# A change to a kernel

A Trainium2 kernel in raw Bass. Each change is traced through the code before it is run; then its result is given, and at the end why.

## The inputs

From the reference program:

~~~python
kernel_name = 'mk_xattn_ffn_d1_seqx_r8_259e78'
~~~

The reference program's inputs, by name, type and shape:

~~~text
x: float32 [4, 512, 128]
ctx_1024: float32 [4, 32, 128]
L0_xattn_Wq: float32 [128, 128]
L0_xattn_Wkv: float32 [128, 256]
L0_xattn_Wout: float32 [128, 128]
L0_xattn_bout: float32 [128]
L0_ffn_slot_query: float32 [1, 16, 128]
L0_ffn_d_Wq: float32 [128, 128]
L0_ffn_d_Wk: float32 [128, 128]
L0_ffn_d_Wv: float32 [128, 128]
L0_ffn_d_Wo: float32 [128, 128]
L0_ffn_d_bq: float32 [128]
L0_ffn_d_bk: float32 [128]
L0_ffn_d_bv: float32 [128]
L0_ffn_d_bo: float32 [128]
L0_ffn_c_Wq: float32 [128, 128]
L0_ffn_c_Wk: float32 [128, 128]
L0_ffn_c_Wv: float32 [128, 128]
L0_ffn_c_Wo: float32 [128, 128]
L0_ffn_c_bq: float32 [128]
L0_ffn_c_bk: float32 [128]
L0_ffn_c_bv: float32 [128]
L0_ffn_c_bo: float32 [128]
L0_ffn_e_ln_g: float32 [16, 128]
L0_ffn_e_ln_b: float32 [16, 128]
L0_ffn_e_W1: float32 [16, 128, 512]
L0_ffn_e_b1: float32 [16, 512]
L0_ffn_e_Wg: float32 [16, 128, 512]
L0_ffn_e_bg: float32 [16, 512]
L0_ffn_e_W2: float32 [16, 512, 128]
L0_ffn_e_b2: float32 [16, 128]
~~~

## The kernel

This version passes the check below. Parts that the changes do not touch are left out, as marked.

~~~python
from contextlib import ExitStack
import concourse.bass as bass
from concourse import mybir
F32 = mybir.dt.float32
BF16 = mybir.dt.bfloat16
ALU = mybir.AluOpType
ACT = mybir.ActivationFunctionType
AX = mybir.AxisListType
P = 128
B = 4
T = 512
NT = T // P
D = 128
H = 16
DH = D // H
MEM = 32
KEYS = MEM + T
S = 16
F = 512
FC = F // P
EPS = 1e-5
SCALE = DH ** -0.5
BIG = -1.0e30
HG = 4
NGB = H // HG
NGROUPS = B * NGB
LEAD = 2
TICKS = 14
UNITS = 11
Q_TERMS = [0, 0, 1, 1, 2, 0]
K_TERMS = [0, 1, 0, 1, 0, 2]
SHIFT_ROW = 2 * DH * len(Q_TERMS)
SLOTS = NGROUPS + 2
A_STATS, A_RSTD, A_NORM, A_T, A_Q, A_SPLITQ, A_K, A_SPLITK, A_V, A_VM = 0, 2, 4, 6, 8, 9, 10, 11, 25, 26
SLOT_QUERY_SLOT, SLOT_QUERY_TICK = 1, 6
SHIFT_TICK = 2
(P_TOK, P_ATT, P_OUT, P_STATS, P_RSTD, P_NORM, P_T, P_KD, P_VD, P_SD, P_QC, P_PT, P_PV, P_SUM) = (
    0, 4, 5, 6, 7, 8, 9, 10, 11, 12, 14, 15, 17, 19)
def projection_step(slot, tick):
    b = (slot + 1) // NGB + 1
    return (b, (slot + 1) % NGB * TICKS + tick) if slot >= -1 and b < B else (None, -1)
def finish_step(slot, tick):
    at = slot - NGB - 1
    return (at // NGB, at % NGB * TICKS + tick) if at >= 0 and at // NGB < B - 1 else (None, -1)
PROJ_USES = {A_T: "xnT", A_Q: "q", A_K: "k", A_V: "v", A_VM: "vmem"}
def count_uses():
    first = ["ctxT", "kmem"] + [(0, n) for n in PROJ_USES.values()]
    second = []
    for slot in range(-LEAD, SLOTS):
        for tick in range(TICKS):
            if tick == SHIFT_TICK and -LEAD <= slot - 1 and slot - 1 + LEAD < NGROUPS:
                first.append(("shift", slot - 1 + LEAD))
            if (slot, tick) == (SLOT_QUERY_SLOT, SLOT_QUERY_TICK):
                first += ["slotT", "slotq"]
            b, n = projection_step(slot, tick)
            if n in PROJ_USES:
                first.append((b, PROJ_USES[n]))
            b, n = finish_step(slot, tick)
            second += finish_uses(b, n)
    for n in range(P_SUM + 1):
        second += finish_uses(B - 1, n)
    return {n: i for i, n in enumerate(first)}, {n: i for i, n in enumerate(second)}
def finish_uses(b, n):
    if P_TOK <= n < P_TOK + NT:
        return [(b, "tok", n - P_TOK)]
    if n in (P_PT, P_PT + 1):
        return [(b, "pT", n - P_PT)]
    if n in (P_PV, P_PV + 1):
        return [(b, "pv", n - P_PV)]
    if n in (P_SD, P_SD + 1):
        return [(b, "sd", n - P_SD)]
    one = {P_ATT: "att", P_OUT: "out", P_T: "xn2T", P_QC: "qc", P_KD: "kd", P_VD: "vd", P_SUM: "sum"}
    return [(b, one[n])] if n in one else []
AREA0, AREA1 = count_uses()
CAUSAL_MADE = 6
CONSTS_MADE = CAUSAL_MADE + 7 + P // S
def program(nc, i, out):
    with ExitStack() as ctx:
        def sb(name, shape, dt=F32):
            return ctx.enter_context(nc.sbuf_tensor(name, shape, dt))
        def ps(name, shape, dt=F32):
            return ctx.enter_context(nc.psum_tensor(name, shape, dt))
        def sem(name):
            return ctx.enter_context(nc.semaphore(name))
# ... lines 85 to 129 left out
        qp = sb("qp", [P, 3, T], BF16)
        kp = sb("kp", [P, 3, KEYS], BF16)
        kmem = sb("kmem", [P, 3, B * MEM], BF16)
        res = sb("res", [P, T])
        resk = sb("resk", [P, T])
# ... lines 135 to 139 left out
        tailmax = [sb(f"tailmax{n}", [P, 2, 2]) for n in range(2)]
# ... lines 141 to 151 left out
        vd = sb("vd", [P, NT, D])
# ... lines 153 to 157 left out
        pd = sb("pd", [P, 2, T])
        pdT = sb("pdT", [P, 2, T])
# ... lines 160 to 221 left out
        NQ_DMA = [16 * (len(Q_TERMS) + (b >= 2)) for b in range(B)]
        ROWS_DMA = 16 * 6
        LATE_DMA = 16 * 12
        NK_DMA = 16 * (2 * len(K_TERMS))
        def wait_area(eng, sem_drained, n):
            if n:
                eng.wait_ge(sem_drained, n)
        def unit_of_scores(group, k):
            if k < 2:
                return 0, [2 * k, 2 * k + 1]
            return (k - 2) // 4 + 1, [(k - 2) % 4]
        def scores_cols(tile):
            return min(MEM + P * (tile + 1), 512)
        finish_banks = [area1, *score_bank, *scoreT_bank]
        bank_of, previous, last_in = {}, {}, {}
# ... lines 237 to 292 left out
            def shift_rows(group):
                sp.wait_ge(area0_drained, AREA0[("shift", group)] + 1)
                b, gl = divmod(group, NGB)
                sp.dma_start(q_stack[b % 2][SHIFT_ROW:SHIFT_ROW + 4, 2 * gl:2 * gl + 2, :],
                             shiftT[group % 2][:, :]).then_inc(shift_in[group % 2], 16)
# ... lines 298 to 358 left out
        def _(pool):
# ... lines 360 to 368 left out
            def rstd_of(n, done_stats, v, mvs, r, s_v, s_r):
                pool.wait_ge(done_stats, n + 1)
                nc.gpsimd.tensor_scalar(v, mvs, EPS, None, ALU.add).then_inc(s_v, 1)
                pool.wait_ge(s_v, n + 1)
                nc.gpsimd.tensor_tensor(r, v, mhalf[:, :], ALU.pow).then_inc(s_r, 1)
            def cut(n, parts, left, s_stacked):
                pool.wait_ge(res_done, n + 1)
                if s_stacked is not None:
                    pool.wait_ge(s_stacked[0], s_stacked[1])
                nc.gpsimd.tensor_copy(parts[1], left).then_inc(q_second, 1)
                pool.wait_ge(q_second, n + 1)
                nc.gpsimd.tensor_tensor(parts[2], left, parts[1], ALU.subtract).then_inc(q_third, 1)
            def cut_q(b):
                cut(2 * b, (None, qp[:, 1, :], qp[:, 2, :]), res[:, :],
                    (q_stacked[b - 1], NQ_DMA[b - 1]) if b else None)
            def cut_k(b):
                stacked = (k_stacked[b - 1], NK_DMA) if b else None
                cut(2 * b + 1, (None, kp[:, 1, MEM:], kp[:, 2, MEM:]), resk[:, :], stacked)
                pool.wait_ge(kmem_part, 3)
                nc.gpsimd.tensor_copy(kp[:, :, 0:MEM], kmem[:, :, MEM * b:MEM * (b + 1)]).then_inc(mem_copied, 1)
# ... lines 389 to 397 left out
            def add_row(n, b, row, normalised):
                pool.wait_ge(normalised, b + 1)
                xb = x[:, b, :, :]
                nc.gpsimd.tensor_tensor(xb, xb, row[:, :].unsqueeze(1).broadcast_to([P, NT, D]),
                                        ALU.add).then_inc(n, 1)
# ... lines 403 to 432 left out
            for slot in range(-LEAD, SLOTS):
                for tick in range(TICKS):
# ... lines 435 to 439 left out
                    if (slot, tick) == (NGB, 0):
                        pool.wait_ge(rows_in, ROWS_DMA)
                        nc.gpsimd.tensor_tensor(slot_rows[:, :], slot_rows[:, :], dbo_row[:, :],
                                                ALU.add).then_inc(o_pool, 1)
                    b, n = projection_step(slot, tick)
                    if n == A_RSTD:
                        rstd_of(b, stats_done, vare[:, :], mv[:, :, 1], rstd[:, :], vare_done, rstd_done)
                    if n == A_SPLITQ:
                        cut_q(b)
                    if n == A_SPLITK + 2:
                        add_row(x_b, b, bout_row, norm_done)
                    if n == A_SPLITK:
                        cut_k(b)
                    b, n = finish_step(slot, tick)
                    if n == P_RSTD:
                        rstd_of(b, stats2_done, vare2[:, :], mv2[:, :, 1], rstd2[:, :], vare2_done, rstd2_done)
# ... lines 456 to 480 left out
        def _(act):
# ... lines 482 to 492 left out
            def slot_queries():
                act.wait_ge(area0_filled, AREA0["slotT"] + 1)
                nc.scalar.activation(slotsT[:, :], area0[:, 0:S], ACT.Copy).then_inc(area0_drained, 1)
                act.wait_ge(area0_filled, AREA0["slotq"] + 1)
                nc.scalar.activation(qdT[:, :], area0[:, 0:S], ACT.Identity,
                                     bias=db["q"][:, 0:1]).then_inc(area0_drained, 1)
            def project(b, step):
                if step == A_T:
                    act.wait_ge(area0_filled, AREA0[(b, "xnT")] + 1)
                    nc.scalar.activation(xnT[:, :], area0[:, :], ACT.Copy).then_inc(area0_drained, 1)
                if step == A_Q:
                    act.wait_ge(area0_filled, AREA0[(b, "q")] + 1)
                    if b:
                        act.wait_ge(q_stacked[b - 1], NQ_DMA[b - 1])
                    nc.scalar.activation(qp[:, 0, :], area0[:, :], ACT.Copy).then_inc(q_first, 1)
                if step == A_K:
                    act.wait_ge(area0_filled, AREA0[(b, "k")] + 1)
                    if b:
                        act.wait_ge(k_stacked[b - 1], NK_DMA)
                    nc.scalar.activation(kp[:, 0, MEM:], area0[:, :], ACT.Copy).then_inc(k_first, 1)
                if step == A_V:
                    act.wait_ge(area0_filled, AREA0[(b, "v")] + 1)
                    if b < 2:
                        act.wait_ge(consts, (2, 4)[b])
                    if b >= 2:
                        act.wait_ge(pv_done, NGB * (b - 1))
                    nc.scalar.activation(v_aug[b % 2][:, :, :, 0:DH],
                                         area0[:, :].rearrange("p (t h d) -> p t h d", t=NT, d=DH),
                                         ACT.Copy).then_inc(area0_drained, 1)
            def finish(b, n):
                uses = finish_uses(b, n)
                if uses:
                    act_waits, bank = AREA1[uses[0]] + 1, bank_of[uses[0]]
                if n == P_ATT:
                    act.wait_ge(area1_filled, act_waits)
                    nc.scalar.activation(attT[:, :], bank[:, :], ACT.Copy).then_inc(attT_done, 1)
                if n == P_T:
                    act.wait_ge(area1_filled, act_waits)
                    nc.scalar.activation(xn2T[:, :], bank[:, :], ACT.Copy).then_inc(xn2T_done, 1)
                if n == P_QC:
                    act.wait_ge(area1_filled, act_waits)
                    nc.scalar.activation(qcT[:, b, :], bank[:, :], ACT.Identity,
                                         bias=cb["q"][:, 0:1]).then_inc(qc_done, 1)
                if n == P_KD:
                    act.wait_ge(area1_filled, act_waits)
                    nc.scalar.activation(kdT[:, :], bank[:, :], ACT.Identity,
                                         bias=db["k"][:, 0:1]).then_inc(kdT_done, 1)
                if n == P_VD:
                    act.wait_ge(area1_filled, act_waits)
                    nc.scalar.activation(vd[:, :, :].rearrange("p t d -> p (t d)"), bank[:, :],
                                         ACT.Copy).then_inc(vd_done, 1)
                if n in (P_SD, P_SD + 1):
                    c = n - P_SD
                    act.wait_ge(sd_chain, 2 * (2 * b + c + 1))
                    nc.scalar.activation(pd[:, c, :], bank[:, :], ACT.Exp, bias=sd_max[:, c:c + 1], scale=SCALE,
                                         accum_out=sd_sum[:, c:c + 1]).then_inc(sd_exp, 1)
                if n in (P_PT, P_PT + 1):
                    act.wait_ge(area1_filled, act_waits)
                    nc.scalar.activation(pdT[:, n - P_PT, :], bank[:, :], ACT.Copy).then_inc(pdT_done, 1)
            def exp_unit(group, u):
                m = UNITS * group + u
                act.wait_ge(scoreT_ready, m + 1)
                if u == 0 and group >= 2:
                    act.wait_ge(pv_done, group - 1)
                nc.scalar.activation(probs[group % 2][:, u, :], scoreT_bank[m % 2][:, :], ACT.Exp,
                                     scale=SCALE).then_inc(exp_done, 1)
            def copy_oT(group):
                act.wait_ge(pv_done, group + 1)
                b, gl = divmod(group, NGB)
                if b:
                    act.wait_ge(area1_filled, AREA1[(b - 1, "tok", NT - 1)] + 1)
                nc.scalar.activation(oT[:, gl, :], pv_bank[:, :], ACT.Copy).then_inc(oT_copied, 1)
            for step in range(A_VM + 1):
                project(0, step)
            for slot in range(-LEAD, SLOTS):
                for tick in range(TICKS):
                    if 0 <= slot < NGROUPS and tick < UNITS:
                        exp_unit(slot, tick)
                    if (slot, tick) == (SLOT_QUERY_SLOT, SLOT_QUERY_TICK):
                        slot_queries()
                    b, n = projection_step(slot, tick)
                    if b is not None:
                        project(b, n)
                    b, n = finish_step(slot, tick)
                    if b is not None:
                        finish(b, n)
                    if tick == 11 and 1 <= slot <= NGROUPS:
                        copy_oT(slot - 1)
            for n in range(P_SUM + 1):
                finish(B - 1, n)
            act.wait_ge(oh_ready, 2)
            act.wait_ge(hT_zeroed, 1)
            nc.scalar.activation(hT[:, :, 0:B], area1[:, 0:B * S].rearrange("p (b e) -> p e b", b=B),
                                 ACT.Copy).then_inc(hT_copied, 1)
            nc.scalar.activation(o_T[:, :], area1[:, B * S:2 * B * S], ACT.Copy).then_inc(hT_copied, 1)
            def copy_uvT(g):
# ... lines 589 to 609 left out
            def c_exponentiate(pair):
                act.wait_ge(c_shifted, pair + 1)
                nc.scalar.activation(c_exp[pair % 2], c_exp[pair % 2], ACT.Exp, scale=SCALE).then_inc(c_exped, 1)
# ... lines 613 to 623 left out
        def _(pe):
# ... lines 625 to 629 left out
            def use1(name):
                if previous[name] is not None:
                    pe.wait_ge(*read(previous[name]))
# ... lines 633 to 645 left out
            def project(b, step):
                if step in PROJ_USES:
                    use0((b, PROJ_USES[step]))
                if step == A_T:
                    pe.wait_ge(norm_done, b + 1)
                    for t in range(NT):
                        mm = nc.tensor.transpose(area0[:, P * t:P * (t + 1)], xn[:, t, :], ident[:, :])
                    mm.then_inc(area0_filled, 1)
                if step == A_Q:
                    nc.tensor.matmul(area0[:, :], wq_cols[:, :], xnT[:, :], start=True, stop=True).then_inc(area0_filled, 1)
                if step == A_K:
                    nc.tensor.matmul(area0[:, :], wk_cols[:, :], xnT[:, :], start=True, stop=True).then_inc(area0_filled, 1)
                if step == A_V:
                    for t in range(NT):
                        mm = nc.tensor.matmul(area0[:, P * t:P * (t + 1)], xnT[:, P * t:P * (t + 1)], wv,
                                              start=True, stop=True)
                    mm.then_inc(area0_filled, 1)
                if step == A_VM:
                    mem = ctxT[:, b, :, :].rearrange("p j m -> p (j m)")
                    nc.tensor.matmul(area0[:, 0:D], mem, wv, start=True, stop=True).then_inc(area0_filled, 1)
# ... lines 666 to 698 left out
            def shift_rows(group):
                use0(("shift", group))
                pe.wait_ge(max_chain, 3 * (group + 1))
                for t in range(NT):
                    mm = nc.tensor.transpose(shift_bank[0:8, P * t:P * (t + 1)],
                                             shift[group % 2][:, t].rearrange("p g a s -> p (g a s)"), identb[:, :])
                mm.then_inc(area0_filled, 1)
            def scoreT_unit(group, u):
                m = UNITS * group + u
                b, gl = divmod(group, NGB)
                if u == 0:
                    pe.wait_ge(shift_in[group % 2], 16 * (group // 2 + 1))
                if m >= 2:
                    pe.wait_ge(exp_done, m - 1)
                bank = scoreT_bank[m % 2]
                q, keys = q_stack[b % 2], k_stack[b % 2]
                def block_of(h, j, at):
                    return nc.tensor.matmul(bank[:, at:at + T - P * j], keys[:, h, MEM + P * j:MEM + P * (j + 1)],
                                            q[:, h // 2, P * j:T], start=(at == 0), stop=True, skip_group_check=True)
                if u < 4:
                    mm = block_of(HG * gl + u, 0, 0)
                elif u < 8:
                    block_of(HG * gl + u - 4, 1, 0)
                    mm = block_of(HG * gl + u - 4, 3, 384)
                elif u < 10:
                    for r in range(2):
                        mm = block_of(HG * gl + 2 * (u - 8) + r, 2, 256 * r)
                else:
                    for j in range(HG):
                        h = HG * gl + j
                        mm = nc.tensor.matmul(bank[32 * j:32 * j + MEM, :], keys[:, h, 0:MEM], q[:, h // 2, :],
                                              start=True, stop=True)
                mm.then_inc(scoreT_ready, 1)
            def pv_piece(group, piece):
                b, gl = divmod(group, NGB)
                pr, v = probs[group % 2], v_aug[b % 2]
                if piece == 0:
                    pe.wait_ge(exp_done, UNITS * (group + 1))
                    if gl == 0:
                        pe.wait_ge(area0_drained, AREA0[(b, "vmem")] + 1)
                    if group:
                        pe.wait_ge(oT_copied, group)
                    nc.tensor.matmul(pv_bank[:, :], v_mem[b % 2][:, gl, :], pr[:, 10, :], start=True, stop=False,
                                     skip_group_check=True)
                    return
                j = (0, 1, 2, 3)[piece - 1]
                pe.wait_ge(diag_done, 3 * group + (1, 2, 3, 3)[j])
                for hj in range(HG):
                    src = (pr[:, hj, :], pr[:, 4 + hj, 0:384], pr[:, 8 + hj // 2, 256 * (hj % 2):256 * (hj % 2) + 256],
                           pr[:, 4 + hj, 384:512])[j]
                    mm = nc.tensor.matmul(pv_bank[32 * hj:32 * hj + DH + 1, P * j:T], v[:, j, HG * gl + hj, :], src,
                                          start=False, stop=(j == 3), skip_group_check=True)
                if j == 3:
                    mm.then_inc(pv_done, 1)
            def finish(b, n):
                for name in finish_uses(b, n):
                    use1(name)
                    bank = bank_of[name]
                if P_TOK <= n < P_TOK + NT:
                    t = n - P_TOK
                    pe.wait_ge(oT_copied, NGB * (b + 1))
                    for gl in range(NGB):
                        mm = nc.tensor.transpose(bank[:, P * gl:P * (gl + 1)], oT[:, gl, P * t:P * (t + 1)], ident[:, :])
                elif n == P_ATT or n == P_T:
                    if n == P_T:
                        pe.wait_ge(norm2_done, b + 1)
                    else:
                        pe.wait_ge(*read((b, "tok", NT - 1)))
                        if b == 0:
                            pe.wait_ge(slot_w_in, 16 * 4)
                    for t in range(NT):
                        mm = nc.tensor.transpose(bank[:, P * t:P * (t + 1)], att[:, t, :], ident[:, :])
                elif n == P_OUT:
                    pe.wait_ge(attT_done, b + 1)
                    for t in range(NT):
                        mm = nc.tensor.matmul(bank[:, P * t:P * (t + 1)], attT[:, P * t:P * (t + 1)], wout[:, :],
                                              start=True, stop=True)
                elif n == P_QC:
                    pe.wait_ge(xn2T_done, b + 1)
                    mm = nc.tensor.matmul(bank[:, :], cw["q"][:, :], xn2T[:, :], start=True, stop=True)
                elif n == P_KD:
                    pe.wait_ge(xn2T_done, b + 1)
                    pe.wait_ge(late_w_in, LATE_DMA)
                    mm = nc.tensor.matmul(bank[:, :], dw["k"][:, :], xn2T[:, :], start=True, stop=True)
                elif n == P_VD:
                    for t in range(NT):
                        mm = nc.tensor.matmul(bank[:, P * t:P * (t + 1)], xn2T[:, P * t:P * (t + 1)], dw["v"][:, :],
                                              start=True, stop=True)
                elif n in (P_SD, P_SD + 1):
                    c = n - P_SD
                    pe.wait_ge(slotq_done, 1)
                    pe.wait_ge(kdT_done, b + 1)
                    mm = nc.tensor.matmul(bank[:, :], qd_heads[:, 8 * c:8 * c + 8, :].rearrange("p h s -> p (h s)"),
                                          kdT[:, :], start=True, stop=True)
                elif n in (P_PT, P_PT + 1):
                    pe.wait_ge(sd_exp, 2 * b + n - P_PT + 1)
                    for t in range(NT):
                        mm = nc.tensor.transpose(bank[:, P * t:P * (t + 1)], pd[:, n - P_PT, P * t:P * (t + 1)],
                                                 ident[:, :])
                elif n in (P_PV, P_PV + 1):
                    pe.wait_ge(pdT_done, 2 * b + n - P_PV + 1)
                    pe.wait_ge(vd_done, b + 1)
                    for t in range(NT):
                        mm = nc.tensor.matmul(bank[:, 0:D], pdT[:, n - P_PV, P * t:P * (t + 1)], vd[:, t, :],
                                              start=(t == 0), stop=(t == NT - 1))
                elif n == P_SUM:
                    pe.wait_ge(od_done, 2 * b + 2)
                    pe.wait_ge(pool_const, CONSTS_MADE)
                    for c in range(2):
                        mm = nc.tensor.matmul(bank[:, 0:S], od[:, c, :], slot_sel[:, :], start=(c == 0), stop=(c == 1))
                else:
                    return
                mm.then_inc(area1_filled, 1)
            for step in range(A_VM + 1):
                project(0, step)
            for slot in range(-LEAD, SLOTS):
                for tick in range(TICKS):
                    if slot + LEAD < NGROUPS:
                        score_unit(slot + LEAD, tick)
                    if 0 <= slot < NGROUPS and tick < UNITS:
                        scoreT_unit(slot, tick)
                    if 1 <= slot <= NGROUPS and tick % 2 == 0 and tick < 10:
                        pv_piece(slot - 1, tick // 2)
                    if tick == SHIFT_TICK and slot > -LEAD and slot - 1 + LEAD < NGROUPS:
                        shift_rows(slot - 1 + LEAD)
                    if (slot, tick) == (SLOT_QUERY_SLOT, SLOT_QUERY_TICK):
# ... lines 825 to 828 left out
                    b, n = finish_step(slot, tick)
                    if b is not None:
                        finish(b, n)
            for n in range(P_SUM + 1):
                finish(B - 1, n)
            pe.wait_ge(ad_done, B)
            nc.tensor.matmul(area0[0:B * S, 0:D], adT[:, :, :].rearrange("p b s -> p (b s)"), dw["o"][:, :],
# ... lines 836 to 938 left out
        def _(dve):
# ... lines 940 to 943 left out
            def norm_stats(n, src, st, m, done, per_tile):
                for t in range(NT):
                    nc.vector.bn_stats(st[:, t, :], src[:, t, :]).then_inc(per_tile, 1)
                dve.wait_ge(per_tile, NT * (n + 1))
                for t in range(NT):
                    ins = nc.vector.bn_aggr(m[:, t, :], st[:, t, :])
                ins.then_inc(done, 1)
            def normalise(n, src, dst, m, r, s_r, done):
                dve.wait_ge(s_r, n + 1)
                for t in range(NT):
                    ins = nc.vector.tensor_scalar(dst[:, t, :], src[:, t, :], m[:, t, 0:1], r[:, t:t + 1],
                                                  ALU.subtract, ALU.mult)
                ins.then_inc(done, 1)
# ... lines 957 to 960 left out
            def project(b, step):
                if step == A_STATS:
                    dve.wait_ge(x_in0 if b == 0 else x_in1, 16 if b == 0 else 16 * (B - 1))
                    norm_stats(b, x[:, b, :, :], stats, mv, stats_done, tile_stats)
                if step == A_NORM:
                    if b:
                        dve.wait_ge(area0_filled, AREA0[(b - 1, "xnT")] + 1)
                    normalise(b, x[:, b, :, :], xn, mv, rstd, rstd_done, norm_done)
                if step == A_Q:
                    dve.wait_ge(q_first, b + 1)
                    if b:
                        dve.wait_ge(q_third, 2 * b - 1)
                    nc.vector.tensor_tensor(res[:, :], area0[:, :], qp[:, 0, :], ALU.subtract).then_inc(res_done, 1)
                    dve.wait_ge(res_done, 2 * b + 1)
                    dve.sem_inc(area0_drained, 1)
                if step == A_K:
                    dve.wait_ge(k_first, b + 1)
                    if b:
                        dve.wait_ge(q_third, 2 * b)
                    nc.vector.tensor_tensor(resk[:, :], area0[:, :], kp[:, 0, MEM:], ALU.subtract).then_inc(res_done, 1)
                    dve.wait_ge(res_done, 2 * b + 2)
                    dve.sem_inc(area0_drained, 1)
                if step == A_VM:
                    dve.wait_ge(area0_filled, AREA0[(b, "vmem")] + 1)
                    dve.wait_ge(ones_set, HG * (1 + (b > 0)))
                    if b >= 2:
                        dve.wait_ge(pv_done, NGB * (b - 1))
                    for j in range(HG):
                        rows = slice(32 * j, 32 * j + 32)
                        ins = nc.vector.tensor_copy(
                            v_mem[b % 2][rows, :, 32 * j:32 * j + DH],
                            area0[rows, 0:D].rearrange("p (g j d) -> p g j d", g=NGB, j=HG)[:, :, j, :])
                    ins.then_inc(area0_drained, 1)
            def reduce_unit(group, k):
                n = TICKS * group + k
                tile, heads = unit_of_scores(group, k)
                dve.wait_ge(scores_ready, n + 1)
                bank = score_bank[n % 3]
                m, cols = rowmax[group % 2], scores_cols(tile)
                if tile == 0:
                    nc.vector.tensor_reduce(m[:, 0, :, k], bank[:, 0:2 * cols].rearrange("p (a n) -> p a n", a=2),
                                            AX.X, ALU.max)
                    nc.vector.tensor_reduce(tailmax[group % 2][:, :, k],
                                            bank[:, 2 * cols:2 * cols + 2 * MEM].rearrange("p (a n) -> p a n", a=2),
                                            AX.X, ALU.max).then_inc(scores_reduced, 1)
                else:
                    h = heads[0]
                    nc.vector.tensor_reduce(m[:, tile, h % 2, h // 2:h // 2 + 1], bank[:, 0:cols], AX.X,
                                            ALU.max).then_inc(scores_reduced, 1)
            def shift_of(group):
                m, sh = rowmax[group % 2], shift[group % 2]
                dve.wait_ge(scores_reduced, TICKS * (group + 1))
                if group >= 2:
                    dve.wait_ge(area0_filled, AREA0[("shift", group - 2)] + 1)
                last = m[:, NT - 1, :, :].rearrange("p g s -> p (g s)")
                nc.vector.tensor_tensor(last, last, tailmax[group % 2][:, :, :].rearrange("p g s -> p (g s)"),
                                        ALU.max).then_inc(max_chain, 1)
                dve.wait_ge(max_chain, 3 * group + 1)
                mm = m[:, :, :, :].rearrange("p t g s -> p (t g) s")
                hi = sh[:, :, :, 0, :].rearrange("p t g s -> p (t g) s")
                lo = sh[:, :, :, 1, :].rearrange("p t g s -> p (t g) s")
                nc.vector.tensor_scalar(hi, mm, -1.0, None, ALU.mult).then_inc(max_chain, 1)
                dve.wait_ge(max_chain, 3 * group + 2)
                nc.vector.scalar_tensor_tensor(out=lo, in0=mm, scalar=-1.0, in1=hi, op0=ALU.mult,
                                               op1=ALU.subtract).then_inc(max_chain, 1)
                dve.wait_ge(area0_filled, AREA0[("shift", group)] + 1)
                if group >= 2:
                    dve.wait_ge(shift_in[group % 2], 16 * (group // 2))
                nc.vector.tensor_copy(shiftT[group % 2][:, :], area0[:, :].bitcast(BF16)[0:8, 0:T])\
                    .then_inc(area0_drained, 1)
            def finish(b, n):
                for name in finish_uses(b, n):
                    filled, bank = AREA1[name] + 1, bank_of[name]
                if P_TOK <= n < P_TOK + NT:
                    t = n - P_TOK
                    if t == 0 and b:
                        dve.wait_ge(att_done, NT * b)
                    heads = bank[:, :].rearrange("p (h c) -> p h c", h=H)
                    dve.wait_ge(area1_filled, filled)
                    nc.vector.reciprocal(rden[:, t, :], heads[:, :, DH]).then_inc(rden_done, 1)
                    dve.wait_ge(rden_done, NT * b + t + 1)
                    nc.vector.tensor_tensor(att[:, t, :].rearrange("p (h d) -> p h d", h=H), heads[:, :, 0:DH],
                                            rden[:, t, :].unsqueeze(2).broadcast_to([P, H, DH]),
                                            ALU.mult).then_inc(att_done, 1)
                if n == P_OUT:
                    dve.wait_ge(area1_filled, filled)
                    dve.wait_ge(x_b, b + 1)
                    xb = x[:, b, :, :].rearrange("p t d -> p (t d)")
                    nc.vector.tensor_tensor(xb, bank[:, :], xb, ALU.add).then_inc(x_added, 1)
                if n == P_STATS:
                    dve.wait_ge(x_added, b + 1)
                    norm_stats(b, x[:, b, :, :], stats2, mv2, stats2_done, tile_stats2)
                if n == P_NORM:
                    normalise(b, x[:, b, :, :], xn2, mv2, rstd2, rstd2_done, norm2_done)
                if n in (P_SD, P_SD + 1):
                    c = n - P_SD
                    dve.wait_ge(area1_filled, filled)
                    nc.vector.tensor_reduce(sd_max[:, c:c + 1], bank[:, :], AX.X, ALU.max,
                                            negate=True).then_inc(sd_chain, 1)
                    dve.wait_ge(sd_chain, 2 * (2 * b + c) + 1)
                    nc.vector.tensor_scalar(sd_max[:, c:c + 1], sd_max[:, c:c + 1], SCALE, None,
                                            ALU.mult).then_inc(sd_chain, 1)
                if n in (P_PV, P_PV + 1):
                    c = n - P_PV
                    dve.wait_ge(area1_filled, filled)
                    dve.wait_ge(sd_exp, 2 * b + c + 1)
                    nc.vector.reciprocal(sd_r[:, c:c + 1], sd_sum[:, c:c + 1]).then_inc(sd_recip, 1)
                    dve.wait_ge(sd_recip, 2 * b + c + 1)
                    nc.vector.scalar_tensor_tensor(
                        out=od[:, c, :].rearrange("p (h d) -> p h d", h=H),
                        in0=bank[:, 0:D].rearrange("p (h d) -> p h d", h=H), scalar=sd_r[:, c:c + 1],
                        in1=slot_head[:, c, :].unsqueeze(2).broadcast_to([P, H, DH]),
                        op0=ALU.mult, op1=ALU.mult).then_inc(od_done, 1)
                if n == P_SUM:
                    dve.wait_ge(area1_filled, filled)
                    nc.vector.tensor_scalar(adT[:, b, :], bank[:, 0:S], db["v"][:, 0:1], None,
                                            ALU.add).then_inc(ad_done, 1)
# ... lines 1078 to 1082 left out
            dve.wait_ge(kmem_part, 1)
            nc.vector.tensor_tensor(resk[:, 0:P], area0[:, 0:P], kmem[:, 0, :], ALU.subtract).then_inc(kmem_part, 1)
            dve.wait_ge(kmem_part, 2)
            nc.vector.tensor_copy(kmem[:, 1, :], resk[:, 0:P]).then_inc(area0_drained, 1)
            dve.wait_ge(area0_drained, AREA0["kmem"] + 1)
            nc.vector.tensor_tensor(kmem[:, 2, :], resk[:, 0:P], kmem[:, 1, :], ALU.subtract).then_inc(kmem_part, 1)
            for step in range(A_STATS + 1, A_VM + 1):
                project(0, step)
            for slot in range(-LEAD, SLOTS):
                for tick in range(TICKS):
                    if slot + LEAD < NGROUPS:
                        reduce_unit(slot + LEAD, tick)
                    if tick == SHIFT_TICK and slot > -LEAD and slot - 1 + LEAD < NGROUPS:
                        shift_of(slot - 1 + LEAD)
                    if (slot, tick) == (-1, 12):
                        nc.vector.memset(q1[SHIFT_ROW:P, :].bitcast(U32), 0).then_inc(q_zeroed, 1)
                        nc.vector.memset(v_mem[1][:, :, :], 0.0).then_inc(v_zero, 1)
                        nc.vector.memset(zero_rows[:, :], 0.0).then_inc(consts, 1)
                        dve.wait_ge(v_zero, 2)
                        values_ones(1)
                    b, n = projection_step(slot, tick)
                    if b is not None:
                        project(b, n)
                    b, n = finish_step(slot, tick)
                    if b is not None:
                        finish(b, n)
            for n in range(P_SUM + 1):
                finish(B - 1, n)
            dve.wait_ge(scoreT_ready, UNITS * NGROUPS)
            nc.vector.memset(hT, 0.0).then_inc(hT_zeroed, 1)
            dve.wait_ge(oh_ready, 1)
# ... lines 1114 to 1197 left out
INS = ["x", "ctx_1024", "L0_xattn_Wq", "L0_xattn_Wkv", "L0_xattn_Wout", "L0_xattn_bout", "L0_ffn_slot_query",
# ... lines 1199 to 1202 left out
def kernel(**inputs):
# ... lines 1204 to 1208 left out
    for name in INS:
        a = np.ascontiguousarray(inputs[name])
        arrays[f"in_{name}"] = a
        args[name] = nc.dram_tensor(f"in_{name}", a.shape, mybir.dt.from_np(a.dtype), kind="ExternalInput").ap()
    out = nc.dram_tensor("out", (B, T, D), F32, kind="ExternalOutput").ap()
# ... lines 1214 to 1217 left out
~~~

## The check

Each version is built for the chip and then run in the instruction-level simulator with its race detector on. The run must end, and the outputs must be finite and agree with the reference within bounds. A version can fail by a data race, a semaphore race, a deadlock, NaN or inf, wrong values, a read of memory that it has not written, or a refusal by the build. The simulator fills memory that was never written with NaN and refuses most reads of bytes that still belong to an earlier tile.

## Change 1, to the kernel above

~~~diff
--- before.py
+++ after.py
@@ -31,15 +31,23 @@
 K_TERMS = [0, 1, 0, 1, 0, 2]
 SHIFT_ROW = 2 * DH * len(Q_TERMS)
 SLOTS = NGROUPS + 2
-A_STATS, A_RSTD, A_NORM, A_T, A_Q, A_SPLITQ, A_K, A_SPLITK, A_V, A_VM = 0, 2, 4, 6, 8, 9, 10, 11, 25, 26
-SLOT_QUERY_SLOT, SLOT_QUERY_TICK = 1, 6
-SHIFT_TICK = 2
-(P_TOK, P_ATT, P_OUT, P_STATS, P_RSTD, P_NORM, P_T, P_KD, P_VD, P_SD, P_QC, P_PT, P_PV, P_SUM) = (
-    0, 4, 5, 6, 7, 8, 9, 10, 11, 12, 14, 15, 17, 19)
+A_STATS, A_RSTD, A_NORM, A_T, A_Q, A_K, A_V, A_VM = 0, 2, 4, 7, 9, 13, 22, 24
+A_END = A_VM + 3
+SLOT_QUERY_SLOT, SLOT_QUERY_TICK = 1, 7
+MAX_TICK, SHIFT_TICK = 1, 4
+PV_TICKS = (2, 5, 8, 11, 12)
+P_TOK, P_ATT, P_OUT, P_STATS, P_RSTD, P_NORM, P_T = (2, 4, 6, 8), 11, 14, 15, 17, 19, 22
+P_KD, P_VD, P_SD, P_QC, P_PT, P_PV, P_SUM = 25, 28, (31, 34), 37, (40, 42), (45, 47), 50
+P_END = P_SUM + 2
+READ = 1
+SCORE_UNITS = [(3, (0,)), (0, (0, 1)), (2, (0,)), (1, (0,)), (3, (1,)), (1, (1,)), (2, (1,)),
+               (3, (2,)), (1, (2,)), (0, (2, 3)), (2, (2,)), (3, (3,)), (1, (3,)), (2, (3,))]
 def projection_step(slot, tick):
+    slot, tick = slot + tick // TICKS, tick % TICKS
     b = (slot + 1) // NGB + 1
     return (b, (slot + 1) % NGB * TICKS + tick) if slot >= -1 and b < B else (None, -1)
 def finish_step(slot, tick):
+    slot, tick = slot + tick // TICKS, tick % TICKS
     at = slot - NGB - 1
     return (at // NGB, at % NGB * TICKS + tick) if at >= 0 and at // NGB < B - 1 else (None, -1)
 PROJ_USES = {A_T: "xnT", A_Q: "q", A_K: "k", A_V: "v", A_VM: "vmem"}
@@ -57,18 +65,13 @@
                 first.append((b, PROJ_USES[n]))
             b, n = finish_step(slot, tick)
             second += finish_uses(b, n)
-    for n in range(P_SUM + 1):
+    for n in range(P_END):
         second += finish_uses(B - 1, n)
     return {n: i for i, n in enumerate(first)}, {n: i for i, n in enumerate(second)}
 def finish_uses(b, n):
-    if P_TOK <= n < P_TOK + NT:
-        return [(b, "tok", n - P_TOK)]
-    if n in (P_PT, P_PT + 1):
-        return [(b, "pT", n - P_PT)]
-    if n in (P_PV, P_PV + 1):
-        return [(b, "pv", n - P_PV)]
-    if n in (P_SD, P_SD + 1):
-        return [(b, "sd", n - P_SD)]
+    for at, what in ((P_TOK, "tok"), (P_PT, "pT"), (P_PV, "pv"), (P_SD, "sd")):
+        if n in at:
+            return [(b, what, at.index(n))]
     one = {P_ATT: "att", P_OUT: "out", P_T: "xn2T", P_QC: "qc", P_KD: "kd", P_VD: "vd", P_SUM: "sum"}
     return [(b, one[n])] if n in one else []
 AREA0, AREA1 = count_uses()
@@ -227,9 +230,7 @@
             if n:
                 eng.wait_ge(sem_drained, n)
         def unit_of_scores(group, k):
-            if k < 2:
-                return 0, [2 * k, 2 * k + 1]
-            return (k - 2) // 4 + 1, [(k - 2) % 4]
+            return SCORE_UNITS[k]
         def scores_cols(tile):
             return min(MEM + P * (tile + 1), 512)
         finish_banks = [area1, *score_bank, *scoreT_bank]
@@ -372,10 +373,8 @@
                 pool.wait_ge(s_v, n + 1)
                 nc.gpsimd.tensor_tensor(r, v, mhalf[:, :], ALU.pow).then_inc(s_r, 1)
             def cut(n, parts, left, s_stacked):
-                pool.wait_ge(res_done, n + 1)
                 if s_stacked is not None:
                     pool.wait_ge(s_stacked[0], s_stacked[1])
-                nc.gpsimd.tensor_copy(parts[1], left).then_inc(q_second, 1)
                 pool.wait_ge(q_second, n + 1)
                 nc.gpsimd.tensor_tensor(parts[2], left, parts[1], ALU.subtract).then_inc(q_third, 1)
             def cut_q(b):
@@ -444,12 +443,12 @@
                     b, n = projection_step(slot, tick)
                     if n == A_RSTD:
                         rstd_of(b, stats_done, vare[:, :], mv[:, :, 1], rstd[:, :], vare_done, rstd_done)
-                    if n == A_SPLITQ:
+                    if n == A_Q + 4:
                         cut_q(b)
-                    if n == A_SPLITK + 2:
+                    if n == A_K + 4:
+                        cut_k(b)
+                    if n == A_K + 6:
                         add_row(x_b, b, bout_row, norm_done)
-                    if n == A_SPLITK:
-                        cut_k(b)
                     b, n = finish_step(slot, tick)
                     if n == P_RSTD:
                         rstd_of(b, stats2_done, vare2[:, :], mv2[:, :, 1], rstd2[:, :], vare2_done, rstd2_done)
@@ -497,20 +496,26 @@
                 nc.scalar.activation(qdT[:, :], area0[:, 0:S], ACT.Identity,
                                      bias=db["q"][:, 0:1]).then_inc(area0_drained, 1)
             def project(b, step):
-                if step == A_T:
+                if step == A_T + READ:
                     act.wait_ge(area0_filled, AREA0[(b, "xnT")] + 1)
                     nc.scalar.activation(xnT[:, :], area0[:, :], ACT.Copy).then_inc(area0_drained, 1)
-                if step == A_Q:
+                if step == A_Q + READ:
                     act.wait_ge(area0_filled, AREA0[(b, "q")] + 1)
                     if b:
                         act.wait_ge(q_stacked[b - 1], NQ_DMA[b - 1])
                     nc.scalar.activation(qp[:, 0, :], area0[:, :], ACT.Copy).then_inc(q_first, 1)
-                if step == A_K:
+                if step == A_Q + 3:
+                    act.wait_ge(res_done, 2 * b + 1)
+                    nc.scalar.activation(qp[:, 1, :], res[:, :], ACT.Copy).then_inc(q_second, 1)
+                if step == A_K + READ:
                     act.wait_ge(area0_filled, AREA0[(b, "k")] + 1)
                     if b:
                         act.wait_ge(k_stacked[b - 1], NK_DMA)
                     nc.scalar.activation(kp[:, 0, MEM:], area0[:, :], ACT.Copy).then_inc(k_first, 1)
-                if step == A_V:
+                if step == A_K + 3:
+                    act.wait_ge(res_done, 2 * b + 2)
+                    nc.scalar.activation(kp[:, 1, MEM:], resk[:, :], ACT.Copy).then_inc(q_second, 1)
+                if step == A_V + READ:
                     act.wait_ge(area0_filled, AREA0[(b, "v")] + 1)
                     if b < 2:
                         act.wait_ge(consts, (2, 4)[b])
@@ -541,14 +546,15 @@
                     act.wait_ge(area1_filled, act_waits)
                     nc.scalar.activation(vd[:, :, :].rearrange("p t d -> p (t d)"), bank[:, :],
                                          ACT.Copy).then_inc(vd_done, 1)
-                if n in (P_SD, P_SD + 1):
-                    c = n - P_SD
+                if n - 1 in P_SD:
+                    c = P_SD.index(n - 1)
+                    bank = bank_of[(b, "sd", c)]
                     act.wait_ge(sd_chain, 2 * (2 * b + c + 1))
                     nc.scalar.activation(pd[:, c, :], bank[:, :], ACT.Exp, bias=sd_max[:, c:c + 1], scale=SCALE,
                                          accum_out=sd_sum[:, c:c + 1]).then_inc(sd_exp, 1)
-                if n in (P_PT, P_PT + 1):
+                if n in P_PT:
                     act.wait_ge(area1_filled, act_waits)
-                    nc.scalar.activation(pdT[:, n - P_PT, :], bank[:, :], ACT.Copy).then_inc(pdT_done, 1)
+                    nc.scalar.activation(pdT[:, P_PT.index(n), :], bank[:, :], ACT.Copy).then_inc(pdT_done, 1)
             def exp_unit(group, u):
                 m = UNITS * group + u
                 act.wait_ge(scoreT_ready, m + 1)
@@ -562,10 +568,12 @@
                 if b:
                     act.wait_ge(area1_filled, AREA1[(b - 1, "tok", NT - 1)] + 1)
                 nc.scalar.activation(oT[:, gl, :], pv_bank[:, :], ACT.Copy).then_inc(oT_copied, 1)
-            for step in range(A_VM + 1):
+            for step in range(A_END):
                 project(0, step)
             for slot in range(-LEAD, SLOTS):
                 for tick in range(TICKS):
+                    if tick == 0 and 2 <= slot:
+                        copy_oT(slot - 2)
                     if 0 <= slot < NGROUPS and tick < UNITS:
                         exp_unit(slot, tick)
                     if (slot, tick) == (SLOT_QUERY_SLOT, SLOT_QUERY_TICK):
@@ -573,12 +581,10 @@
                     b, n = projection_step(slot, tick)
                     if b is not None:
                         project(b, n)
-                    b, n = finish_step(slot, tick)
+                    b, n = finish_step(slot, tick - READ)
                     if b is not None:
                         finish(b, n)
-                    if tick == 11 and 1 <= slot <= NGROUPS:
-                        copy_oT(slot - 1)
-            for n in range(P_SUM + 1):
+            for n in range(P_END):
                 finish(B - 1, n)
             act.wait_ge(oh_ready, 2)
             act.wait_ge(hT_zeroed, 1)
@@ -754,8 +760,8 @@
                 for name in finish_uses(b, n):
                     use1(name)
                     bank = bank_of[name]
-                if P_TOK <= n < P_TOK + NT:
-                    t = n - P_TOK
+                if n in P_TOK:
+                    t = P_TOK.index(n)
                     pe.wait_ge(oT_copied, NGB * (b + 1))
                     for gl in range(NGB):
                         mm = nc.tensor.transpose(bank[:, P * gl:P * (gl + 1)], oT[:, gl, P * t:P * (t + 1)], ident[:, :])
@@ -784,22 +790,24 @@
                     for t in range(NT):
                         mm = nc.tensor.matmul(bank[:, P * t:P * (t + 1)], xn2T[:, P * t:P * (t + 1)], dw["v"][:, :],
                                               start=True, stop=True)
-                elif n in (P_SD, P_SD + 1):
-                    c = n - P_SD
+                elif n in P_SD:
+                    c = P_SD.index(n)
                     pe.wait_ge(slotq_done, 1)
                     pe.wait_ge(kdT_done, b + 1)
                     mm = nc.tensor.matmul(bank[:, :], qd_heads[:, 8 * c:8 * c + 8, :].rearrange("p h s -> p (h s)"),
                                           kdT[:, :], start=True, stop=True)
-                elif n in (P_PT, P_PT + 1):
-                    pe.wait_ge(sd_exp, 2 * b + n - P_PT + 1)
+                elif n in P_PT:
+                    c = P_PT.index(n)
+                    pe.wait_ge(sd_exp, 2 * b + c + 1)
                     for t in range(NT):
-                        mm = nc.tensor.transpose(bank[:, P * t:P * (t + 1)], pd[:, n - P_PT, P * t:P * (t + 1)],
+                        mm = nc.tensor.transpose(bank[:, P * t:P * (t + 1)], pd[:, c, P * t:P * (t + 1)],
                                                  ident[:, :])
-                elif n in (P_PV, P_PV + 1):
-                    pe.wait_ge(pdT_done, 2 * b + n - P_PV + 1)
+                elif n in P_PV:
+                    c = P_PV.index(n)
+                    pe.wait_ge(pdT_done, 2 * b + c + 1)
                     pe.wait_ge(vd_done, b + 1)
                     for t in range(NT):
-                        mm = nc.tensor.matmul(bank[:, 0:D], pdT[:, n - P_PV, P * t:P * (t + 1)], vd[:, t, :],
+                        mm = nc.tensor.matmul(bank[:, 0:D], pdT[:, c, P * t:P * (t + 1)], vd[:, t, :],
                                               start=(t == 0), stop=(t == NT - 1))
                 elif n == P_SUM:
                     pe.wait_ge(od_done, 2 * b + 2)
@@ -809,7 +817,7 @@
                 else:
                     return
                 mm.then_inc(area1_filled, 1)
-            for step in range(A_VM + 1):
+            for step in range(A_END):
                 project(0, step)
             for slot in range(-LEAD, SLOTS):
                 for tick in range(TICKS):
@@ -817,8 +825,8 @@
                         score_unit(slot + LEAD, tick)
                     if 0 <= slot < NGROUPS and tick < UNITS:
                         scoreT_unit(slot, tick)
-                    if 1 <= slot <= NGROUPS and tick % 2 == 0 and tick < 10:
-                        pv_piece(slot - 1, tick // 2)
+                    if 1 <= slot <= NGROUPS and tick in PV_TICKS:
+                        pv_piece(slot - 1, PV_TICKS.index(tick))
                     if tick == SHIFT_TICK and slot > -LEAD and slot - 1 + LEAD < NGROUPS:
                         shift_rows(slot - 1 + LEAD)
                     if (slot, tick) == (SLOT_QUERY_SLOT, SLOT_QUERY_TICK):
@@ -829,7 +837,7 @@
                     b, n = finish_step(slot, tick)
                     if b is not None:
                         finish(b, n)
-            for n in range(P_SUM + 1):
+            for n in range(P_END):
                 finish(B - 1, n)
             pe.wait_ge(ad_done, B)
             nc.tensor.matmul(area0[0:B * S, 0:D], adT[:, :, :].rearrange("p b s -> p (b s)"), dw["o"][:, :],
@@ -966,21 +974,21 @@
                     if b:
                         dve.wait_ge(area0_filled, AREA0[(b - 1, "xnT")] + 1)
                     normalise(b, x[:, b, :, :], xn, mv, rstd, rstd_done, norm_done)
-                if step == A_Q:
+                if step == A_Q + 2:
                     dve.wait_ge(q_first, b + 1)
                     if b:
                         dve.wait_ge(q_third, 2 * b - 1)
                     nc.vector.tensor_tensor(res[:, :], area0[:, :], qp[:, 0, :], ALU.subtract).then_inc(res_done, 1)
                     dve.wait_ge(res_done, 2 * b + 1)
                     dve.sem_inc(area0_drained, 1)
-                if step == A_K:
+                if step == A_K + 2:
                     dve.wait_ge(k_first, b + 1)
                     if b:
                         dve.wait_ge(q_third, 2 * b)
                     nc.vector.tensor_tensor(resk[:, :], area0[:, :], kp[:, 0, MEM:], ALU.subtract).then_inc(res_done, 1)
                     dve.wait_ge(res_done, 2 * b + 2)
                     dve.sem_inc(area0_drained, 1)
-                if step == A_VM:
+                if step == A_VM + READ:
                     dve.wait_ge(area0_filled, AREA0[(b, "vmem")] + 1)
                     dve.wait_ge(ones_set, HG * (1 + (b > 0)))
                     if b >= 2:
@@ -998,9 +1006,9 @@
                 bank = score_bank[n % 3]
                 m, cols = rowmax[group % 2], scores_cols(tile)
                 if tile == 0:
-                    nc.vector.tensor_reduce(m[:, 0, :, k], bank[:, 0:2 * cols].rearrange("p (a n) -> p a n", a=2),
+                    nc.vector.tensor_reduce(m[:, 0, :, heads[0] // 2], bank[:, 0:2 * cols].rearrange("p (a n) -> p a n", a=2),
                                             AX.X, ALU.max)
-                    nc.vector.tensor_reduce(tailmax[group % 2][:, :, k],
+                    nc.vector.tensor_reduce(tailmax[group % 2][:, :, heads[0] // 2],
                                             bank[:, 2 * cols:2 * cols + 2 * MEM].rearrange("p (a n) -> p a n", a=2),
                                             AX.X, ALU.max).then_inc(scores_reduced, 1)
                 else:
@@ -1023,6 +1031,7 @@
                 dve.wait_ge(max_chain, 3 * group + 2)
                 nc.vector.scalar_tensor_tensor(out=lo, in0=mm, scalar=-1.0, in1=hi, op0=ALU.mult,
                                                op1=ALU.subtract).then_inc(max_chain, 1)
+            def shift_copy(group):
                 dve.wait_ge(area0_filled, AREA0[("shift", group)] + 1)
                 if group >= 2:
                     dve.wait_ge(shift_in[group % 2], 16 * (group // 2))
@@ -1031,8 +1040,8 @@
             def finish(b, n):
                 for name in finish_uses(b, n):
                     filled, bank = AREA1[name] + 1, bank_of[name]
-                if P_TOK <= n < P_TOK + NT:
-                    t = n - P_TOK
+                if n in P_TOK:
+                    t = P_TOK.index(n)
                     if t == 0 and b:
                         dve.wait_ge(att_done, NT * b)
                     heads = bank[:, :].rearrange("p (h c) -> p h c", h=H)
@@ -1052,16 +1061,16 @@
                     norm_stats(b, x[:, b, :, :], stats2, mv2, stats2_done, tile_stats2)
                 if n == P_NORM:
                     normalise(b, x[:, b, :, :], xn2, mv2, rstd2, rstd2_done, norm2_done)
-                if n in (P_SD, P_SD + 1):
-                    c = n - P_SD
+                if n in P_SD:
+                    c = P_SD.index(n)
                     dve.wait_ge(area1_filled, filled)
                     nc.vector.tensor_reduce(sd_max[:, c:c + 1], bank[:, :], AX.X, ALU.max,
                                             negate=True).then_inc(sd_chain, 1)
                     dve.wait_ge(sd_chain, 2 * (2 * b + c) + 1)
                     nc.vector.tensor_scalar(sd_max[:, c:c + 1], sd_max[:, c:c + 1], SCALE, None,
                                             ALU.mult).then_inc(sd_chain, 1)
-                if n in (P_PV, P_PV + 1):
-                    c = n - P_PV
+                if n in P_PV:
+                    c = P_PV.index(n)
                     dve.wait_ge(area1_filled, filled)
                     dve.wait_ge(sd_exp, 2 * b + c + 1)
                     nc.vector.reciprocal(sd_r[:, c:c + 1], sd_sum[:, c:c + 1]).then_inc(sd_recip, 1)
@@ -1086,14 +1095,16 @@
             nc.vector.tensor_copy(kmem[:, 1, :], resk[:, 0:P]).then_inc(area0_drained, 1)
             dve.wait_ge(area0_drained, AREA0["kmem"] + 1)
             nc.vector.tensor_tensor(kmem[:, 2, :], resk[:, 0:P], kmem[:, 1, :], ALU.subtract).then_inc(kmem_part, 1)
-            for step in range(A_STATS + 1, A_VM + 1):
+            for step in range(A_STATS + 1, A_END):
                 project(0, step)
             for slot in range(-LEAD, SLOTS):
                 for tick in range(TICKS):
                     if slot + LEAD < NGROUPS:
                         reduce_unit(slot + LEAD, tick)
-                    if tick == SHIFT_TICK and slot > -LEAD and slot - 1 + LEAD < NGROUPS:
+                    if tick == MAX_TICK and slot > -LEAD and slot - 1 + LEAD < NGROUPS:
                         shift_of(slot - 1 + LEAD)
+                    if tick == SHIFT_TICK + READ and slot > -LEAD and slot - 1 + LEAD < NGROUPS:
+                        shift_copy(slot - 1 + LEAD)
                     if (slot, tick) == (-1, 12):
                         nc.vector.memset(q1[SHIFT_ROW:P, :].bitcast(U32), 0).then_inc(q_zeroed, 1)
                         nc.vector.memset(v_mem[1][:, :, :], 0.0).then_inc(v_zero, 1)
@@ -1103,10 +1114,10 @@
                     b, n = projection_step(slot, tick)
                     if b is not None:
                         project(b, n)
-                    b, n = finish_step(slot, tick)
+                    b, n = finish_step(slot, tick - READ)
                     if b is not None:
                         finish(b, n)
-            for n in range(P_SUM + 1):
+            for n in range(P_END):
                 finish(B - 1, n)
             dve.wait_ge(scoreT_ready, UNITS * NGROUPS)
             nc.vector.memset(hT, 0.0).then_inc(hT_zeroed, 1)
~~~

### Trace

1. Hunks in order.
 - Constants: A_* become 7, 9, 13, 22, 24; `A_END` is 27; P_* spread out to 50; `PV_TICKS`, `READ`, `MAX_TICK` and `SCORE_UNITS` are new.
 - `projection_step` and `finish_step` normalise a tick outside 0..13.
 - `count_uses` and `finish_uses` use the new tuples (AREA0, AREA1 order).
 - `unit_of_scores` reads a table (`score_bank`, rowmax).
 - Pool `cut` loses the res_done wait and the level-1 copy; the cuts move to A_Q+4 and A_K+4, and add_row to A_K+6.
 - ACT: reads move one step later, it gains the level-1 copies (qp, kp, `q_second`), and the exp of sd moves one step on.
 - ACT: `copy_oT` goes from tick 11 to tick 0 of the next slot, and finish uses tick - READ.
 - PE: tuple indices; pv pieces at ticks 2, 5, 8, 11, 12.
 - DVE: reads later; the rowmax index is `heads[0] // 2`; `shift_of` is split into tick 1 and `shift_copy` at tick 5; finish uses tick - READ.

2. Is `SCORE_UNITS` complete? Tile 0 has (0,1) and (2,3); tiles 1, 2 and 3 each list heads 0 to 3. That is 2 + 12 = 14 = TICKS. For tile 0, `heads[0] // 2` gives 0 and 1, the old k. The index stays legal. The body of `score_unit` is left out, but it can call the same table through `unit_of_scores`.

3. Do the new ACT copies replace Pool's safely? ACT waits `res_done, 2 * b + 1`, reads `res`, writes `qp[:, 1, :]` and increments `q_second`. The old level 1 was read by the stacking DMAs; ACT already waited `q_stacked[b - 1]` at A_Q + 1. For k it waited `k_stacked[b - 1]` at A_K + 1. Pool then waits `q_second, n + 1`, which implies the res_done that ACT saw. DVE rewrites `res` only after `q_third >= 2b-1`, which follows both reads. Counts per batch are still two, q before k on ACT (steps 12 and 16). ScalarE may read fp32 SBUF and write bf16 SBUF. This place holds.

4. Does q/k splitting hang? Step 10 ACT q_first, step 11 DVE res_done and drain, step 12 ACT q_second, step 13 PE K matmul and Pool's third part. Each waits only on earlier steps. K: PE 13, ACT 14, DVE 15, ACT 16, Pool 17, likewise forward.

5. Does the split shift work? At slot s the group is s+1. DVE tick 1 waits scores_reduced 14*(group+1), all issued in the slot before. PE transposes at tick 4 after `max_chain` 3*(group+1). `shift_copy` at DVE tick 5 follows reduce_unit of tick 5, whose PE unit comes after the tick-4 transpose. The next area0 use on PE is at tick 7 at the earliest. No cycle arises, and `shiftT` reuse is still guarded by shift_in.

6. `copy_oT` now: slots 2 to 17 copy groups 0 to 15. Group g is copied at slot g+2, tick 0. PE needs `oT_copied >= group` at pv_piece(group, 0), slot group+1, tick 2; copy of group-1 is at slot group+1, tick 0. It needs pv_done = group, given at slot group, tick 12. Fine. For batch b > 0 the wait on tok(b-1, 3) is at slot 4b+2, tick 0, while PE makes that tok at slot 4b+1, tick 8. Fine.

7. Who else waits on `pv_done`? Two project steps for b >= 2 do: ACT at A_V + READ and DVE at A_VM + READ, both `wait_ge(pv_done, NGB * (b - 1))`. The pv pieces used to end at tick 8 and A_V was 25. Both have moved, so the order needs to be worked out.
 For b = 2, `(slot + 1) // 4 + 1 = 2` gives slots 3 to 6. PE fills "v" at n = 22 = 14 + 8: slot 4, tick 8. ACT reads it at n = 23: slot 4, tick 9, after waiting pv_done >= 4. PE fills "vmem" at n = 24: slot 4, tick 10.
 pv_done = 4 needs group 3. `pv_piece(slot - 1, PV_TICKS.index(tick))` handles group 3 in slot 4; piece 4, the only one with `mm.then_inc(pv_done, 1)`, falls at tick 12.

8. Can PE get from tick 10 to tick 12? At slot 4, tick 10, PE runs `project(2, A_VM)`, whose first line is `use0((2, "vmem"))`. The body of use0 is left out. The printed `wait_area(eng, sem_drained, n)` waits the drained count up to n, and AREA0 numbers the uses of area0 in the prologue and the slots in PE order, with "v" just before "vmem". Both write the same bank, from column 0, so the fill of "vmem" has to wait for the drain of "v".
 That drain is `.then_inc(area0_drained, 1)` on ACT's v_aug copy, behind the pv_done wait. So PE at tick 10 waits for ACT at tick 9, and ACT waits for an increment that PE only issues at tick 12.

9. Could anything else raise either semaphore? pv_done has only the piece-4 increment; after group 2 (slot 3, tick 12) it is 3. area0_drained is raised by DVE too, but its next drain is vmem at step 25, which waits area0_filled for vmem, not yet filled, and also pv_done >= 4. `shift_copy` of slot 4 was already counted before "v". So no engine breaks the ring. PE, ACT and DVE execute their streams in order, and the sequencer cannot skip a wait.

10. Was this closed before? Old: piece 4 at slot 4, tick 8; v at n = 25, slot 4, tick 11; vmem at tick 12. All forward. In the prologue batch 0 has no pv wait, and batch 1 has none either, so slots -2 to 3 run through. For b = 3 the same collision would recur at slot 8.

11. Remaining places. Finish starts at slot 5, so it lies after the hang: ACT and DVE at tick - READ with floor division give finish_step(slot-1, 13) at tick 0, which is consistent. The sd exp uses `bank_of[(b, "sd", c)]` one step after DVE's reduce and waits sd_chain 2*(2b+c+1). `read`, `stack_q` and the SP loop are left out.

12. Weighing: the copies, the table and the shift split hold on the printed lines. The pv_done ring at slot 4 is met on every schedule, before any finish work. Its only unseen link is use0, and without its wait vmem would overwrite area0 while ACT is still to read it. The forecast is a hang: PE at the area0_drained wait, ACT at pv_done >= 4.

Verdict before the run: it deadlocks (chance of passing: 3 in 100).

### Result

The version deadlocked.

~~~text
DeadlockException: Deadlock detected!
simulate(): machine quiescent with 56 timeline(s) still parked — deadlock:
  core 0 I-183: parked on SemWait { wait: SyncWait { sync_type: semaphore, id: 120, ant_name: Some("area0_drained"), wait_mode: sem_ge_imm, wait_value: Some(26), wait_reg: None }, receive_overhead_ns: 0 }
  core 0 I-1958: parked on SemWait { wait: SyncWait { sync_type: semaphore, id: 120, ant_name: Some("area0_drained"), wait_mode: sem_ge_imm, wait_value: Some(24), wait_reg: None }, receive_overhead_ns: 29 }
  core 0 I-4200: parked on SemWait { wait: SyncWait { sync_type: semaphore, id: 130, ant_name: Some("scores_ready"), wait_mode: sem_ge_imm, wait_value: Some(96), wait_reg: None }, receive_overhead_ns: 7 }
[cut]
~~~

## Trying a fix

Steps 7 and 8 found it. In the cut message, `area0_drained` at 24 matches PE before "vmem" (AREA0 index 24); 26 is SP awaiting shift 6, and `scores_ready` 96 DVE at slot 4, tick 11. The v read must fall no earlier than piece 4, "vmem" after both.

~~~diff
--- before.py
+++ after.py
@@ -32,5 +32,5 @@
 SHIFT_ROW = 2 * DH * len(Q_TERMS)
 SLOTS = NGROUPS + 2
-A_STATS, A_RSTD, A_NORM, A_T, A_Q, A_K, A_V, A_VM = 0, 2, 4, 7, 9, 13, 22, 24
+A_STATS, A_RSTD, A_NORM, A_T, A_Q, A_K, A_V, A_VM = 0, 2, 4, 7, 9, 13, 25, 27
 A_END = A_VM + 3
 SLOT_QUERY_SLOT, SLOT_QUERY_TICK = 1, 7
~~~

For batch 2, PE fills "v" at slot 4, tick 11, issues piece 4 at tick 12 and needs the drain only at tick 13. ACT reads at tick 12 and DVE drains "vmem" at slot 5, tick 0, before the next shift. Batch 3 repeats this at slots 8 and 9. `A_END` follows, and the AREA0 order is unchanged. The finish steps, never reached before, look forward-ordered; a race or deadlock there, resting on left-out lines, is the main risk. Chance of passing: 83 in 100.

The patched version passed the check.

The run confirms that batches 2 and 3 get past the ring and that the finish steps end with right values; the patched version was not run on a chip. The patch cures the fault, but puts `A_V` back to 25. "The v read must fall no earlier than piece 4" is too strong: on the printed lines ACT may wait at tick 9, as in change 1, if PE refills "vmem" after piece 4; that was not run.

## Why change 1 failed

An engine may not wait for a drain whose holder waits for an increment that the same engine issues later. The rule comes from in-order streams: each engine runs its waits in program order. Before the change, piece 4 stood ahead of both the "v" and the "vmem" fill in PE's stream, so the reuse wait on `pv_done` was harmless. A chip would hang too, since the wait cycle is in the program itself; not run there.

The trace in hindsight. The forecast was right; steps 7 and 8 decided it, and they hold. Step 7 does not list `exp_unit`, whose first unit also waits on `pv_done`, for `group - 1`; that wait asks for the piece 4 of the slot before, so it takes no part in the ring. Step 8 rested on the left-out `use0`; the message's wait value agrees with the recounted drain of "v" and so supports it. Step 12's place for PE fits that value, though the message does not name the engine; ACT's wait on `pv_done` is not among the printed lines of the message. Step 10's recurrence for batch 3 at slot 8 was not run, because the first hang hides it. The pass of the patched version supports steps 3 to 6 and step 11 in the simulator only.

To carry over. When a change moves producers and consumers to new ticks in hand-ordered engine streams, recompute for each batch with a reuse wait the slot and tick of the awaited increment, and check that the engine that issues it needs nothing that the waiter does after its wait, such as a drain, before it issues that increment.
